# A change to a kernel

A Trainium2 kernel in raw Bass. Each change is traced through the code before it is run; then its result is given, and at the end why.

## The inputs

From the reference program:

~~~python
kernel_name = 'mk_macaron_d2_jaxref_r8_c91a48'
~~~

The reference program's inputs, by name, type and shape:

~~~text
L0_attn_x: float32 [2, 1024, 256]
L0_attn_w_qkv: float32 [6144, 256]
L0_attn_w_out: float32 [256, 2048]
L0_ffn_w_gate_up: float32 [2048, 256]
L0_ffn_w_proj: float32 [256, 1024]
L1_attn_W_Q: float32 [256, 256]
L1_attn_W_K: float32 [256, 256]
L1_attn_W_V: float32 [256, 256]
L1_ffn_gate_w: float32 [8, 256]
L1_ffn_gate_b: float32 [8]
L1_ffn_W1: float32 [8, 128, 256]
L1_ffn_W2: float32 [8, 256, 128]
L1_ffn_W3: float32 [8, 128, 256]
L1_ffn_Ws1: float32 [128, 256]
L1_ffn_Ws2: float32 [256, 128]
L1_ffn_Ws3: float32 [128, 256]
~~~

## The kernel

This version passes the check below. Parts that the changes do not touch are left out, as marked.

~~~python
import math
import numpy as np
import concourse.bass as bass
from concourse import mybir
from concourse.alu_op_type import AluOpType as ALU
B, S, D = 2, 1024, 256
P = 128
TT = S // P
DC = D // P
HALF = 512
NHALF = S // HALF
TPH = HALF // P
# ... lines 13 to 23 left out
def shape_tables():
# ... lines 25 to 40 left out
    xpos = np.stack(rows, 0).transpose(2, 0, 1, 3).astype(f).copy()
# ... lines 42 to 50 left out
    def __init__(self, sem, per_b=0, per_pair=0):
        self.sem, self.per_b, self.per_pair = sem, per_b, per_pair
# ... lines 53 to 55 left out
def build_program(nc, x, w_qkv, w_out, w_gu, w_proj, W_Q, W_K, W_V, gate_w, gate_b, W1, W2, W3, Ws1, Ws2, Ws3,
# ... lines 57 to 70 left out
    ident = sb("ident", [P, P], f32)
# ... lines 72 to 164 left out
    Pm = sb("Pm", [P, 2, S], f32)
    PT_hi = sb("PT_hi", [P, 2, TT, 2 * P], f32r)
    PT_lo = sb("PT_lo", [P, 2, TT, 2 * P], f32r)
    QK_hi = sb("QK_hi", [P, 2, 2, S], f32r)
    QK_lo = sb("QK_lo", [P, 2, 2, S], f32r)
    V_hi = sb("V_hi", [P, TT, 2 * HD], f32r)
    V_lo = sb("V_lo", [P, TT, 2 * HD], f32r)
    aT_hi = sb("aT_hi", [P, 3, DC, 2 * HD], f32r)
    aT_lo = sb("aT_lo", [P, 3, DC, 2 * HD], f32r)
    oT_hi = sb("oT_hi", [P, 2, D], f32r)
    oT_lo = sb("oT_lo", [P, 2, D], f32r)
    O_hi = sb("O_hi", [P, 2, 2 * P], f32r)
    O_lo = sb("O_lo", [P, 2, 2 * P], f32r)
    rp_a = sb("rp_a", [P, 2, HALF], f32)
    rp_q = sb("rp_q", [P, 2, HALF], f32)
    place["at"] = max(place["at"], top_stage)
    rp_s = sb("rp_s", [P, 2, HALF], f32)
    rp_b = sb("rp_b", [P, 2, HALF], f32)
    nmax = sb("nmax", [P, 16], f32)
    nbias = sb("nbias", [P, 16], f32)
    rsum = sb("rsum", [P, 16], f32)
    rinv = sb("rinv", [P, 16], f32)
    early_att = place["at"]
    a_raw = sb("a_raw", [P, 3, 2, D], f32)
    o_raw = sb("o_raw", [P, DC, 2 * HD], f32)
    rope = sb("rope", [P, 2, S], f32)
    top_att = place["at"]
    assert top_stage <= early_att
    assert max(top_setup, top_ffn, top_moe, top_ret, top_att) <= nc.sbuf_usable_end, \
        [t - nc.sbuf_usable_end for t in (top_setup, top_ffn, top_moe, top_ret, top_att)]
    def fl(ap):
        return ap.bitcast(f32)
    FFN_X = [0, TT + HEADS * TT]
    ATT_X = TT
    MOE_X = [FFN_X[1] + TT, FFN_X[1] + TT + NX * TT + TT]
    RET_X = MOE_X[0] + NX * TT
    X_ALL = MOE_X[1] + NX * TT
    LN_X = [FFN_X[0], ATT_X, FFN_X[1], MOE_X[0], RET_X, MOE_X[1]]
    NLN = len(LN_X)
    def x_final(l, t):
        if l in (4, NLN):
            return MOE_X[l // NLN] + TPH * down_no[NX - 1, t // TPH] + t % TPH + 1
        return LN_X[l] - TT + t + 1
    LN_BANKS = {(1, 1): (0, 1), (2, 0): (0, 1)}
    SLOTS = 2 * TT
    FIRST = 2
    MIDDLE = {2: ("v", 2), 3: ("qk", 1, 2), 4: ("qk", 1, 3), 5: ("qk", 1, 0), 6: ("op", 0), 7: ("op", 1), 8: ("qk", 1, 1),
              9: ("op", 2), 10: ("qk", 0, 2), 11: ("op", 3), 12: ("qk", 0, 3), 13: ("qk", 0, 0), 14: ("op", 4), 15: ("op", 5),
              16: ("qk", 0, 1), 17: ("op", 6)}
    BEHIND_PV = {3: ("wo", 0), 7: ("wT", 1), 9: ("wT", 0), 11: ("wT", 2)}
    END = {17: [("v", 0), ("op", 7)]}
    PRE = [("wT", 1), ("wT", 0), ("wT", 2), ("qk", 0, 2), ("qk", 0, 0), ("v", 0), ("qk", 0, 3), ("qk", 0, 1)]
    PRE_BANK = [0, 1, 7, 2, 3, 7, 4, 5]
    PRE_QK = [item for item in PRE if item[0] == "qk"]
# ... lines 219 to 224 stand in the diff
        return [MIDDLE[z]] if not (last and for_next(MIDDLE[z])) else []
    def behind_pv(z, last):
        return [BEHIND_PV[z]] if z in BEHIND_PV and not (last and for_next(BEHIND_PV[z])) else []
    def at_end(z, last):
        return [item for item in END.get(z, []) if not (last and for_next(item))]
    def numbered(last):
        order = [item for z in range(FIRST, SLOTS + FIRST) for item in middle(z, last) + behind_pv(z, last) + at_end(z, last)]
        kinds = [item[0] for item in order]
        return {item: (i, sum(k in ("wo", "wT", "v") for k in kinds[:i]), kinds[:i].count("op")) for i, item in enumerate(order)}
    place, place_last = numbered(False), numbered(True)
    N_SIDE, N_SIDE_LAST = len(place), len(place_last)
    N_OUT = SLOTS // 2
    N_SPLIT, N_SPLIT_LAST = (sum(i[0] in ("wo", "wT", "v") for i in p) for p in (place, place_last))
    PRE_SPLIT = 4
    from contextlib import ExitStack
    ctx = ExitStack()
    with ctx:
        def signal(name, per_b=0, per_pair=0):
            return Signal(ctx.enter_context(nc.semaphore(name)), per_b + per_pair * PAIRS, per_pair)
        two_banks = [ctx.enter_context(nc.psum_tensor(f"banks{i}", [P, 2 * HALF], f32)) for i in range(4)]
        bank = [two_banks[i // 2][:, (i % 2) * HALF:(i % 2 + 1) * HALF] for i in range(8)]
        consts_in = signal("consts_in")
        QUANT = [(0, NG_GU // 2), (NG_GU // 2, NG_GU), (NG_GU, NG)]
        w_in, w_abs, w_bf16, w_sign, quant_step = (
            [signal(f"{n}{i}") for i in range(len(QUANT))] for n in ("w_in", "w_abs", "w_bf16", "w_sign", "quant_step"))
        N_QUANT = 9
        identb_made, gw_split = signal("identb_made"), signal("gw_split")
        setup_T, setup_copied, setup_copied_v = signal("setup_T"), signal("setup_copied"), signal("setup_copied_v")
        x_in = signal("x_in", 16)
        x_out = signal("x_out", 2 * 16)
        x_added = signal("x_added", X_ALL)
        x_added.per_pair = SLOTS
        N_LN_STEPS = 6
        ln_stats, ln_step = signal("ln_stats", NLN * TT), signal("ln_step", NLN * NHALF * N_LN_STEPS)
        ln_var, ln_rstd = signal("ln_var", NLN * NHALF), signal("ln_rstd", NLN * NHALF)
        xn_ready = signal("xn_ready", NLN * TT)
        xT_psum, xT_hi_done, xT_done = (signal(n, NLN * NHALF * DC) for n in ("xT_psum", "xT_hi_done", "xT_done"))
        NS = NHALF * FT
        gate_ready, up_ready, silu_done, h_ready, h_hi_done, h_lo_done, h_sq_done = (
            signal(n, 2 * NS) for n in ("gate_ready", "up_ready", "silu_done", "h_ready", "h_hi_done", "h_lo_done", "h_sq_done"))
        sq_added, SQ_ADDS = signal("sq_added", 2 * NHALF * (FT - 1)), NHALF * (FT - 1)
        down_ready, ms_ready, inv_ready = (signal(n, 2 * TT) for n in ("down_ready", "ms_ready", "inv_ready"))
        moe_in = [signal(f"moe_in{i}", NX * 48) for i in range(2)]
        mo_wT, mo_whi = signal("mo_wT", 2 * NX * 2), signal("mo_whi", 2 * NX * 2)
        mo_wlo = signal("mo_wlo", 2 * NX * 2)
        lgT_psum, lgT_copied = signal("lgT_psum", 2 * NHALF), signal("lgT_copied", 2 * NHALF)
        mo_logits, router_step, router_exp = signal("mo_logits", 2), signal("router_step", 2 * 20), signal("router_exp", 2)
        mo_gate, mo_up, mo_silu, mo_h_ready, mo_hi_done, mo_lo_done = (
            signal(n, 2 * NX * NHALF) for n in ("mo_gate", "mo_up", "mo_silu", "mo_h_ready", "mo_hi_done", "mo_lo_done"))
# ... lines 274 to 293 left out
        s_ready, max_done, bias_done, exp_done, rinv_done = (
            signal(n, 0, SLOTS) for n in ("s_ready", "max_done", "bias_done", "exp_done", "rinv_done"))
        pT_psum, pT_hi_done, pT_lo_done = (signal(n, 0, 2 * SLOTS) for n in ("pT_psum", "pT_hi_done", "pT_lo_done"))
        pv_ready, o_hi_done, o_lo_done = (signal(n, 0, SLOTS // 2) for n in ("pv_ready", "o_hi_done", "o_lo_done"))
# ... lines 298 to 324 left out
        def _(sp):
            sp.dma_start(ident[:], t_ident).then_inc(consts_in.sem, 16)
# ... lines 327 to 399 left out
        def _(pool):
# ... lines 401 to 405 left out
            with pool.Fori(0, B) as b:
# ... lines 407 to 437 left out
                def rope_step(j0, cos_made, pair, r, k):
# ... lines 439 to 444 left out
                    part = QK_hi[:, r, k // 2, half * HALF:(half + 1) * HALF]
                    nc.gpsimd.tensor_tensor(QK_lo[:, r, k // 2, half * HALF:(half + 1) * HALF], rp_q[:, i, :], fl(part),
# ... lines 447 to 494 left out
        def _(act):
            copy = ACT.Copy
# ... lines 497 to 500 left out
            for i, (g0, g1) in enumerate(QUANT):
                raw = raw_gu[:, g0:g1, :] if i < 2 else raw_p[:]
                nc.scalar.activation(q_sign[:, g0:g1, :], raw, ACT.Sign).then_inc(w_sign[i].sem, 1)
                nc.scalar.activation(q_w[:, g0:g1, :], raw, copy).then_inc(w_bf16[i].sem, 1)
            def ln_hi(b, l, half):
                for c in range(DC):
                    act.wait_ge(xT_psum.sem, xT_psum.at(b, l * LN_GROUPS + half * DC + c + 1))
                    nc.scalar.activation(xT_hi[:, c, half * HALF:(half + 1) * HALF], bank[LN_BANKS.get((l, half), (6, 7))[c]],
                                         copy).then_inc(xT_hi_done.sem, 1)
            act.wait_ge(consts_in.sem, 64)
            nc.scalar.activation(identb[:], ident[:], copy).then_inc(identb_made.sem, 1)
            act.wait_ge(setup_T.sem, 1)
            nc.scalar.activation(gwT_hi[:].rearrange("p c e -> p (c e)"), bank[2][:, 0:DC * NE], copy).then_inc(setup_copied.sem, 1)
            ln_hi(0, 0, 0)
            for i, (c, r0) in enumerate(SETUP_GU):
                act.wait_ge(setup_T.sem, 1 + i + 1)
                nc.scalar.activation(WguT[:, c, r0 * P:(r0 + 4) * P], bank[SETUP_BANK[i % 4]].bitcast(bf16)[:, 0:HALF],
                                     copy).then_inc(setup_copied.sem, 1)
            for i in range(1, N_WP, 2):
                act.wait_ge(setup_T.sem, 1 + N_GU + i + 1)
                nc.scalar.activation(WpT[:, 2 * i:2 * i + 2, :].rearrange("p a d -> p (a d)"), bank[SETUP_BANK[i]].bitcast(bf16)[:, 0:HALF],
                                     copy).then_inc(setup_copied.sem, 1)
            with act.Fori(0, B) as b:
                def ffn(f, l):
# ... lines 525 to 530 left out
                    def hi(s):
                        act.wait_ge(h_ready.sem, h_ready.at(b, f * NS + s + 1))
                        nc.scalar.activation(hT_hi[:, s // FT, s % FT, :], ff_h[:, s % 2, :], copy).then_inc(h_hi_done.sem, 1)
                    def square(s):
                        half, ht = s // FT, s % FT
                        if ht > 2:
                            act.wait_ge(sq_added.sem, sq_added.at(b, f * SQ_ADDS + half * (FT - 1) + ht - 2))
                        to = ff_sq[:, s % 2, :] if ht else sq_sum[:, half, 0, :]
                        nc.scalar.activation(to, ff_h[:, s % 2, :], ACT.Square).then_inc(h_sq_done.sem, 1)
                    for s in range(NS):
                        silu(s)
                        if s:
                            hi(s - 1)
                            square(s - 1)
                        if s == 3:
                            ln_hi(b, l, 1)
                        if s == NS - 3:
                            ln_hi(b, l + 1, 0)
                    hi(NS - 1)
                    square(NS - 1)
                    if f == 0:
                        for i in range(PRE_EARLY):
                            first_part(i + 1, None, bank[PRE_BANK[i]], PRE[i])
                    else:
                        expert_weights_hi(0, 0)
                        expert_weights_hi(0, 1)
                def first_part(count, pair, src, item):
                    act.wait_ge(misc_ready.sem, misc_ready.at(b, count, pair))
                    if item[0] == "wo":
                        to = oT_hi[:].rearrange("p r d -> p (r d)")
                    elif item[0] == "wT":
                        to = aT_hi[:, item[1]].rearrange("p c o -> p (c o)")
                    else:
                        to = V_hi[:, 2 * item[1]:2 * item[1] + 2, :].rearrange("p t o -> p (t o)")
                    nc.scalar.activation(to, src, copy).then_inc(misc_hi.sem, 1)
                def v_hi(count, pair, i):
                    act.wait_ge(v_psum.sem, v_psum.at(b, count, pair))
                    nc.scalar.activation(V_hi[:, 2 * i:2 * i + 2, :].rearrange("p t o -> p (t o)"), bank[6],
                                         copy).then_inc(v_hi_done.sem, 1)
                def rope_shift_step(count, j0, pair, k, src):
                    i = j0 % 2
                    act.wait_ge(misc_ready.sem, misc_ready.at(b, count, pair))
                    if j0 >= 2:
                        act.wait_ge(rope_b.sem, rope_b.at(b, j0 - 1, pair))
                    nc.scalar.activation(rp_s[0:64, i, :], src[64:128, :], copy).then_inc(rope_shift.sem, 1)
                    nc.scalar.activation(rp_s[64:128, i, :], src[0:64, :], copy).then_inc(rope_shift.sem, 1)
                def rope_hi(j0, pair, r, k):
                    act.wait_ge(rope_sum.sem, rope_sum.at(b, j0 + 1, pair))
                    half = k % 2
                    nc.scalar.activation(QK_hi[:, r, k // 2, half * HALF:(half + 1) * HALF], rp_q[:, j0 % 2, :],
                                         copy).then_inc(qk_hi.sem, 1)
                def exponentials(z, n):
                    act.wait_ge(bias_done.sem, bias_done.at(b, z + 1, n))
# ... lines 584 to 595 stand in the diff
                        count = len(PRE) + work[item][0] + 1
                        if item[0] == "qk":
                            rope_shift_step(count, 4 + QK_ORDER.index(item), n, item[2], bank[7])
                        elif item[0] != "op":
                            first_part(count, n, bank[7], item)
                    waiting = None
                    for z in range(FIRST, SLOTS + FIRST):
# ... lines 603 to 609 stand in the diff
                            rope_hi(4 + QK_ORDER.index(waiting), n, waiting[1], waiting[2])
                        if z in PV_AT:
                            w = PV_AT[z]
                            act.wait_ge(pv_ready.sem, pv_ready.at(b, w + 1, n))
                            nc.scalar.activation(O_hi[:, w % 2, :], bank[6][:, 0:2 * P], copy).then_inc(o_hi_done.sem, 1)
                        if z == SLOTS + FIRST - 1 and last:
                            ln_hi(b, 2, 0)
# ... lines 617 to 623 stand in the diff
                        for item in at_end(z, last):
                            side_work(item)
                            if item == ("v", 0):
                                v_hi(3, n, 1)
                        if z == FIRST:
                            v_hi(2, n, 3)
                def attention():
                    def ahead(i):
                        item = PRE[i]
                        if item[0] == "qk":
                            rope_shift_step(i + 1, PRE_QK.index(item), None, item[2], bank[PRE_BANK[i]])
                        else:
                            first_part(i + 1, None, bank[PRE_BANK[i]], item)
                    ahead(2)
                    ahead(3)
                    ahead(4)
                    ahead(5)
                    ln_hi(b, 1, 1)
                    rope_hi(0, None, 0, PRE_QK[0][2])
                    rope_hi(1, None, 0, PRE_QK[1][2])
                    ahead(6)
                    v_hi(1, None, 1)
                    rope_hi(2, None, 0, PRE_QK[2][2])
                    ahead(7)
                    for z in range(FIRST):
                        exponentials(z, None)
                    rope_hi(3, None, 0, PRE_QK[3][2])
                    probs_hi(0, None)
                    with act.Fori(0, PAIRS - 1) as n:
                        attention_pair(n, False)
                    attention_pair(PAIRS - 1, True)
                def expert_weights_hi(m, e):
                    n = 2 * (m * NX + e)
                    act.wait_ge(mo_wT.sem, mo_wT.at(b, n + 1))
                    nc.scalar.activation(w13_hi[:, e % LAG].rearrange("p a c i -> p (a c i)"), bank[6], copy).then_inc(mo_whi.sem, 1)
                    act.wait_ge(mo_wT.sem, mo_wT.at(b, n + 2))
                    nc.scalar.activation(w2_hi[:, e % LAG, :], bank[7][:, 0:D], copy).then_inc(mo_whi.sem, 1)
                def experts(m, l):
                    def silu_hi(e, half):
                        i = up_no[e, half]
                        u = m * len(UPS) + i
                        act.wait_ge(mo_gate.sem, mo_gate.at(b, u + 1))
                        if i >= 2:
                            act.wait_ge(mo_h_ready.sem, mo_h_ready.at(b, u - 1))
                        nc.scalar.activation(mo_s[:, i % 2, :], bank[2 * (i % 2)], ACT.Silu).then_inc(mo_silu.sem, 1)
                        act.wait_ge(mo_h_ready.sem, mo_h_ready.at(b, u + 1))
                        nc.scalar.activation(mT_hi[:, e % LAG, half * HALF:(half + 1) * HALF], mo_h[:, i % 2, :],
                                             copy).then_inc(mo_hi_done.sem, 1)
                    def logits_copy(half):
                        act.wait_ge(lgT_psum.sem, lgT_psum.at(b, m * NHALF + half + 1))
                        nc.scalar.activation(lgT[:, half * HALF:(half + 1) * HALF], bank[4 + half][0:NE, :], copy).then_inc(lgT_copied.sem, 1)
# ... lines 675 to 695 left out
                def retention_weights_hi(part):
                    act.wait_ge(ret_in.sem, ret_in.at(b, 16 * 3))
                    nc.scalar.activation(r_hi[:, part].rearrange("p c o -> p (c o)"), r_raw[:, part].rearrange("p c o -> p (c o)"),
                                         copy).then_inc(r_hi_done.sem, 1)
                def retention_weights_rotated(part):
                    act.wait_ge(r_lo_done.sem, r_lo_done.at(b, 2))
                    of, to = ((r_hi, r_rot_hi), (r_lo, r_rot_lo))[part]
                    for m in range(2):
                        src = fl(of[:, m]).rearrange("p c (i two) -> p c i two", two=2)
                        dst = to[:, m].rearrange("p c (i two) -> p c i two", two=2)
                        nc.scalar.activation(dst[:, :, :, 0], src[:, :, :, 1], copy, scale=-1.0).then_inc(r_rot_done.sem, 1)
                        nc.scalar.activation(dst[:, :, :, 1], src[:, :, :, 0], copy).then_inc(r_rot_done.sem, 1)
                def retention(l):
                    def q_hi(k):
                        m, oc, half = RET_QK[k]
                        act.wait_ge(r_sum.sem, r_sum.at(b, k + 1))
                        nc.scalar.activation(rq_hi[:, m, oc, half * HALF:(half + 1) * HALF], ra_[:, k % 2, :], copy).then_inc(r_qhi.sem, 1)
                    def v_hi(t):
                        act.wait_ge(r_v_ready.sem, r_v_ready.at(b, t + 1))
                        nc.scalar.activation(rv_hi[:, t, :], bank[4 + t % 4][:, 0:D], copy).then_inc(r_vhi.sem, 1)
# ... lines 716 to 726 left out
                    for i, (nh, mt, c0) in enumerate(RET_STEPS):
# ... lines 728 to 730 left out
                        nc.scalar.activation(at_hi[:, mt, c0:], ra_[:, i % 2, c0:], copy).then_inc(r_athi.sem, 1)
# ... lines 732 to 741 left out
        def _(dve):
# ... lines 743 to 778 left out
            def part(i, n, q):
# ... lines 780 to 784 left out
            for i in range(len(QUANT)):
                dve.wait_ge(w_abs[i].sem, 1)
                nc.vector.tensor_reduce(part(i, 0, q_sum), part(i, 0, q_abs), AX, ALU.add).then_inc(quant_step[i].sem, 1)
            for i in range(len(QUANT)):
                nc.vector.tensor_scalar(part(i, 0, q_scale), part(i, 1, q_sum), 1.0 / GROUP, None, ALU.mult).then_inc(quant_step[i].sem, 1)
            for i in range(len(QUANT)):
                nc.vector.tensor_scalar(part(i, 0, q_scale2), part(i, 2, q_scale), 1e-8, None, ALU.max).then_inc(quant_step[i].sem, 1)
            for i in range(len(QUANT)):
                nc.vector.tensor_scalar(part(i, 0, q_thr), part(i, 3, q_scale2), 0.5 + 1 / 512, None, ALU.mult).then_inc(quant_step[i].sem, 1)
# ... lines 794 to 797 left out
            def mask(i):
                nc.vector.tensor_tensor(part(i, 0, q_mask), part(i, 0, q_abs), over_groups(part(i, 4, q_thr)),
                                        ALU.is_gt).then_inc(quant_step[i].sem, 1)
            def size(i):
                nc.vector.tensor_tensor(part(i, 0, q_size), part(i, 5, q_mask), over_groups(part(i, 0, q_scale2)),
                                        ALU.mult).then_inc(quant_step[i].sem, 1)
            def signed(i):
                dve.wait_ge(w_sign[i].sem, 1)
                nc.vector.tensor_tensor(part(i, 0, q_what), part(i, 6, q_size), part(i, 0, q_sign), ALU.mult).then_inc(quant_step[i].sem, 1)
            def difference(i):
                dve.wait_ge(w_bf16[i].sem, 1)
                nc.vector.tensor_tensor(part(i, 0, q_diff), part(i, 7, q_what), part(i, 0, q_w), ALU.subtract).then_inc(quant_step[i].sem, 1)
            def straight_through(i):
                nc.vector.tensor_tensor(part(i, 0, q_out), part(i, 0, q_w), part(i, 8, q_diff), ALU.add).then_inc(quant_step[i].sem, 1)
# ... lines 812 to 832 left out
            with dve.Fori(0, B) as b:
# ... lines 834 to 879 left out
                                expert_weights_lo(0, 1)
                    ln_variance(b, l, 1)
                    for s in range(NS):
                        product(s)
                        if s:
                            lo(s - 1)
                        if s == 0:
                            ln_normalise(b, l, 1)
                        if s == 3:
                            ln_lo(b, l, 1)
                        if s == FT + 1:
                            down(0)
                            ln_variance(b, l + 1, 0)
                        if s == FT + 2:
                            ln_normalise(b, l + 1, 0)
                        if s == NS - 3:
                            ln_lo(b, l + 1, 0)
                    lo(NS - 1)
                    if f == 0:
                        for i in range(PRE_EARLY):
                            second_part(i + 1, None, bank[PRE_BANK[i]], PRE[i])
                    else:
                        expert_weights_lo(0, 0)
                    down(1)
                def second_part(made, pair, src, item):
                    dve.wait_ge(misc_hi.sem, misc_hi.at(b, made, pair))
                    if item[0] == "wo":
                        to, of = (x[:].rearrange("p r d -> p (r d)") for x in (oT_lo, oT_hi))
                    elif item[0] == "wT":
                        to, of = (x[:, item[1]].rearrange("p c o -> p (c o)") for x in (aT_lo, aT_hi))
                    else:
                        to, of = (x[:, 2 * item[1]:2 * item[1] + 2, :].rearrange("p t o -> p (t o)") for x in (V_lo, V_hi))
                    nc.vector.tensor_tensor(to, src, fl(of), ALU.subtract).then_inc(misc_read.sem, 1)
                def v_lo(count, pair, i):
                    dve.wait_ge(v_hi_done.sem, v_hi_done.at(b, count, pair))
                    to, of = (x[:, 2 * i:2 * i + 2, :].rearrange("p t o -> p (t o)") for x in (V_lo, V_hi))
                    nc.vector.tensor_tensor(to, bank[6], fl(of), ALU.subtract).then_inc(v_lo_done.sem, 1)
                def rope_cos(j0, pair, k, src):
                    half = k % 2
                    dve.wait_ge(rope_shift.sem, rope_shift.at(b, 2 * (j0 + 1), pair))
                    nc.vector.tensor_tensor(rp_a[:, j0 % 2, :], src, rope[:, 0, half * HALF:(half + 1) * HALF],
                                            ALU.mult).then_inc(misc_read.sem, 1)
                def maximum(z, n):
                    q = z % SLOTS
                    dve.wait_ge(s_ready.sem, s_ready.at(b, z + 1, n))
                    nc.vector.tensor_reduce(nmax[:, q:q + 1], two_banks[z % 2][:], AX, ALU.max,
                                            negate=True).then_inc(max_done.sem, 1)
                    dve.wait_ge(max_done.sem, max_done.at(b, z + 1, n))
                    nc.vector.tensor_scalar(nbias[:, q:q + 1], nmax[:, q:q + 1], SM_SCALE, None, ALU.mult).then_inc(bias_done.sem, 1)
                def sum_inverse(z, n):
# ... lines 930 to 940 stand in the diff
                    for j in range(2):
                        q = 2 * w + j
                        t = q % TT
                        nc.vector.scalar_tensor_tensor(X[:, t, :], bank[7][:, j * D:(j + 1) * D], rinv[:, q:q + 1],
                                                       X[:, t, :], ALU.mult, ALU.add).then_inc(x_added.sem, 1)
                        if last and q >= TT:
                            ln_statistics(b, 2, t)
                def attention_pair(n, last):
                    work = place_last if last else place
                    def side_work(item):
                        if item[0] == "qk":
                            rope_cos(4 + QK_ORDER.index(item), n, item[2], bank[7])
                        elif item[0] == "op":
                            add_head(item[1], len(PRE) + work[item][0] + 1, n, last)
                        else:
                            second_part(PRE_SPLIT + work[item][1] + 1, n, bank[7], item)
                    for z in range(FIRST, SLOTS + FIRST):
                        if z < SLOTS or not last:
                            maximum(z, n)
                        if z - 1 < SLOTS or not last:
                            sum_inverse(z - 1, n)
                        for item in middle(z, last):
                            side_work(item)
                        if z in PV_AT:
                            w = PV_AT[z]
                            dve.wait_ge(o_hi_done.sem, o_hi_done.at(b, w + 1, n))
                            nc.vector.tensor_tensor(O_lo[:, w % 2, :], bank[6][:, 0:2 * P], fl(O_hi[:, w % 2, :]),
                                                    ALU.subtract).then_inc(o_lo_done.sem, 1)
                        if z == SLOTS + FIRST - 1 and last:
                            ln_lo(b, 2, 0)
# ... lines 971 to 977 stand in the diff
                            ln_normalise(b, 2, 0)
                        for item in at_end(z, last):
                            side_work(item)
                            if item == ("v", 0):
                                v_lo(3, n, 1)
                        if z == FIRST:
                            v_lo(2, n, 3)
                def attention():
                    def ahead(i):
                        item = PRE[i]
                        if item[0] == "qk":
                            rope_cos(PRE_QK.index(item), None, item[2], bank[PRE_BANK[i]])
                        else:
                            second_part(1 + sum(before[0] != "qk" for before in PRE[:i]), None, bank[PRE_BANK[i]], item)
                    def rope_add(j):
                        dve.wait_ge(misc_read.sem, misc_read.at(b, PRE.index(PRE_QK[j]) + 1))
                        dve.wait_ge(rope_b.sem, rope_b.at(b, j + 1))
                        if j >= 2:
                            dve.wait_ge(qk_lo.sem, qk_lo.at(b, j - 1))
                        nc.vector.tensor_tensor(rp_q[:, j % 2, :], rp_a[:, j % 2, :], rp_b[:, j % 2, :], ALU.add).then_inc(rope_sum.sem, 1)
                    def rope_lo(j):
                        _, r, k = PRE_QK[j]
                        part = (slice(None), r, k // 2, slice(k % 2 * HALF, (k % 2 + 1) * HALF))
                        dve.wait_ge(qk_hi.sem, qk_hi.at(b, j + 1))
                        nc.vector.tensor_tensor(QK_lo[part], rp_q[:, j % 2, :], fl(QK_hi[part]), ALU.subtract).then_inc(qk_lo.sem, 1)
                    ln_variance(b, 1, 1)
                    ahead(2)
                    ln_normalise(b, 1, 1)
                    ahead(3)
                    ahead(4)
                    ln_lo(b, 1, 1)
                    rope_add(0)
                    rope_add(1)
                    ahead(5)
                    rope_lo(0)
                    rope_lo(1)
                    ahead(6)
                    rope_add(2)
                    rope_lo(2)
                    v_lo(1, None, 1)
                    ahead(7)
                    for z in range(FIRST):
                        maximum(z, None)
                    rope_add(3)
                    rope_lo(3)
                    sum_inverse(0, None)
                    probs_lo(0, None)
                    with dve.Fori(0, PAIRS - 1) as n:
                        attention_pair(n, False)
                    attention_pair(PAIRS - 1, True)
# ... lines 1028 to 1125 left out
                def retention_weights_lo(part):
                    dve.wait_ge(r_hi_done.sem, r_hi_done.at(b, part + 1))
                    nc.vector.tensor_tensor(r_lo[:, part].rearrange("p c o -> p (c o)"), r_raw[:, part].rearrange("p c o -> p (c o)"),
                                            fl(r_hi[:, part].rearrange("p c o -> p (c o)")), ALU.subtract).then_inc(r_lo_done.sem, 1)
# ... lines 1130 to 1208 left out
        def _(pe):
# ... lines 1210 to 1214 left out
            def transpose_x(b, l, half):
                for c in range(DC):
                    for j in range(TPH):
# ... lines 1218 to 1220 left out
                        last = nc.tensor.transpose(bank[LN_BANKS.get((l, half), (6, 7))[c]][:, j * P:(j + 1) * P],
                                                   XN[:, t, c * P:(c + 1) * P], ident[:])
                    last.then_inc(xT_psum.sem, 1)
            pe.wait_ge(consts_in.sem, 64)
            for c in range(DC):
                last = nc.tensor.transpose(bank[2][:, c * NE:(c + 1) * NE], gw_raw[:, c * P:(c + 1) * P], ident[0:NE, 0:NE])
# ... lines 1227 to 1246 left out
            with pe.Fori(0, B) as b:
# ... lines 1248 to 1302 left out
                        for i in range(PRE_EARLY):
                            weights(PRE[i][1], bank[PRE_BANK[i]])
                    else:
                        x_ready(l + 1, 0)
                        expert_weights(0, 0)
                    down(1)
                def weights(m, to):
                    for c in range(DC):
                        for r in range(2):
                            last = nc.tensor.transpose(to[:, (c * 2 + r) * P:(c * 2 + r + 1) * P],
                                                       a_raw[:, m, r, c * P:(c + 1) * P], ident[:])
                    last.then_inc(misc_ready.sem, 1)
                def out_weights():
                    for r in range(2):
                        for c in range(DC):
                            last = nc.tensor.transpose(bank[7][:, r * D + c * P:r * D + (c + 1) * P],
                                                       o_raw[:, c, r * HD:(r + 1) * HD], ident[:])
                    last.then_inc(misc_ready.sem, 1)
                def project(r, k, to):
                    m, half = k // 2, k % 2
                    cols, head = slice(half * HALF, (half + 1) * HALF), slice(r * HD, (r + 1) * HD)
                    for c in range(DC):
                        last = split3(to, aT_hi[:, m, c, head], aT_lo[:, m, c, head], xT_hi[:, c, cols], xT_lo[:, c, cols],
                                      c == 0, c == DC - 1)
                    last.then_inc(misc_ready.sem, 1)
                def values(i, to, ready):
                    for t in (2 * i, 2 * i + 1):
                        rows = slice(t * P, (t + 1) * P)
                        for c in range(DC):
                            last = split3(to[:, t % 2 * 2 * HD:(t % 2 + 1) * 2 * HD], xT_hi[:, c, rows], xT_lo[:, c, rows],
                                          aT_hi[:, 2, c, :], aT_lo[:, 2, c, :], c == 0, c == DC - 1)
                    last.then_inc(ready.sem, 1)
                def out_project(w):
                    r = w // (TT // 2)
                    for j in range(2):
                        q = slice(j * P, (j + 1) * P)
                        last = split3(bank[7][:, j * D:(j + 1) * D], O_hi[:, w % 2, q], O_lo[:, w % 2, q], oT_hi[:, r, :], oT_lo[:, r, :],
                                      True, True)
                    last.then_inc(misc_ready.sem, 1)
                QK_READY = {0: 3, TPH: 4, TT: 7, TT + TPH: 8, SLOTS: 8 + 3}
                def scores_of(z, n):
                    r, q = z % SLOTS // TT, slice(z % TT * P, (z % TT + 1) * P)
                    if z in QK_READY:
                        pe.wait_ge(qk_lo.sem, qk_lo.at(b, QK_READY[z], n))
                    if z >= 2:
                        pe.wait_ge(exp_done.sem, exp_done.at(b, z - 1, n))
                    for half in range(NHALF):
                        if z < FIRST and n is None and half == 0:
                            continue
                        cols = slice(half * HALF, (half + 1) * HALF)
# ... lines 1353 to 1368 stand in the diff
                    def side_work(item):
                        at, _, outs = work[item]
                        pe.wait_ge(misc_read.sem, misc_read.at(b, len(PRE) + at - outs, n))
                        pe.wait_ge(x_added.sem, x_added.at(b, ATT_X + 2 * outs, n))
                        if item[0] == "wo":
                            pe.wait_ge(o_in.sem, o_in.at(b, 16, n))
                            out_weights()
                        elif item[0] == "wT":
                            pe.wait_ge(a_in.sem, a_in.at(b, 2 * 48, n))
                            weights(item[1], bank[7])
                        elif item[0] == "qk":
                            project(item[1], item[2], bank[7])
                        elif item[0] == "v":
                            values(item[1], bank[7], misc_ready)
                        else:
                            pe.wait_ge(o_lo_done.sem, o_lo_done.at(b, item[1] + 1, n))
                            out_project(item[1])
                    def times_v(w):
                        hw = slice(w // (TT // 2) * HD, (w // (TT // 2) + 1) * HD)
                        if w:
                            pe.wait_ge(o_lo_done.sem, o_lo_done.at(b, w, n))
                        else:
                            pe.wait_ge(v_lo_done.sem, v_lo_done.at(b, 2, n))
                            pe.wait_ge(misc_read.sem, misc_read.at(b, len(PRE) + 1, n))
                        for kt in range(TT):
                            if kt % 4 == 0:
                                pe.wait_ge(pT_lo_done.sem, pT_lo_done.at(b, 4 * w + 3 + kt // 4, n))
                            done = split3(bank[6][:, 0:2 * P], V_hi[:, kt, hw], V_lo[:, kt, hw], PT_hi[:, w % 2, kt, :], PT_lo[:, w % 2, kt, :],
                                          kt == 0, kt == TT - 1)
                        done.then_inc(pv_ready.sem, 1)
                    for z in range(FIRST, SLOTS + FIRST):
                        if z < SLOTS or not last:
                            scores_of(z, n)
                        for item in middle(z, last):
                            side_work(item)
                        if z in PV_AT:
                            times_v(PV_AT[z])
                        if z == SLOTS + FIRST - 1 and last:
                            transpose_x(b, 2, 0)
# ... lines 1408 to 1414 stand in the diff
                                pe.wait_ge(o_lo_done.sem, o_lo_done.at(b, SLOTS // 2, n))
                                values(1, bank[6], v_psum)
                        if z == FIRST:
                            pe.wait_ge(v_lo_done.sem, v_lo_done.at(b, 1, n))
                            values(3, bank[6], v_psum)
                def attention(l):
                    x_ready(l, 0)
                    for i, item in enumerate(PRE):
                        if i < PRE_EARLY:
                            continue
                        if 3 <= i <= 4:
                            pe.wait_ge(x_added.sem, x_added.at(b, ATT_X + i - 4))
                        if 3 <= i <= 5:
                            pe.wait_ge(misc_read.sem, misc_read.at(b, i - 2))
                        if item[0] == "wT":
                            weights(item[1], bank[PRE_BANK[i]])
                        elif item[0] == "qk":
                            project(item[1], item[2], bank[PRE_BANK[i]])
                        else:
                            values(item[1], bank[PRE_BANK[i]], misc_ready)
                        if i == 5:
                            pe.wait_ge(misc_read.sem, misc_read.at(b, PRE_EARLY))
                            transpose_x(b, l, 1)
                            values(1, bank[6], v_psum)
                            x_ready(l, 1)
                    pe.wait_ge(qk_lo.sem, qk_lo.at(b, 2))
                    for z in range(FIRST):
                        q, cols = slice(z * P, (z + 1) * P), slice(0, HALF)
                        split3(two_banks[z][:, cols], QK_hi[:, 0, 0, q], QK_lo[:, 0, 0, q], QK_hi[:, 0, 1, cols], QK_lo[:, 0, 1, cols], True, True)
                    for z in range(FIRST):
                        scores_of(z, None)
                    transpose_probs(0, None)
                    with pe.Fori(0, PAIRS - 1) as n:
                        attention_pair(n, False)
                    attention_pair(PAIRS - 1, True)
                def expert_weights(m, e):
                    n = m * NX + e
                    pe.wait_ge(moe_in[n % 2].sem, moe_in[n % 2].at(b, 48 * (n // 2 + 1)))
                    if e:
                        pe.wait_ge(mo_wlo.sem, mo_wlo.at(b, 2 * n))
                    for a in range(2):
                        for c in range(DC):
                            last = nc.tensor.transpose(bank[6][:, (a * DC + c) * EI:(a * DC + c + 1) * EI],
                                                       moe_raw[:, n % 2, a, c * P:(c + 1) * P], ident[:])
                    last.then_inc(mo_wT.sem, 1)
                    for c in range(DC):
                        last = nc.tensor.transpose(bank[7][:, c * P:(c + 1) * P], moe_raw[:, n % 2, 2, c * EI:(c + 1) * EI], ident[:])
                    last.then_inc(mo_wT.sem, 1)
                def experts(m, l):
                    def up(e, half):
# ... lines 1465 to 1482 left out
                    def down(e, half):
                        n = 2 * down_no[e, half]
                        pe.wait_ge(mo_lo_done.sem, mo_lo_done.at(b, m * len(UPS) + up_no[e, half] + 1))
                        for i in range(2):
                            if n:
                                pe.wait_ge(x_added.sem, x_added.at(b, MOE_X[m] + 2 * (n + i - 1)))
                            elif i == 0:
# ... lines 1490 to 1505 left out
                    def logits_back():
                        for t in range(TT):
                            last = nc.tensor.transpose(bank[4][:, t * NE:(t + 1) * NE], lgT[:, t * P:(t + 1) * P], ident[0:NE, 0:NE])
# ... lines 1509 to 1529 left out
                def retention(l):
# ... lines 1531 to 1561 left out
                    def mix(t):
# ... lines 1563 to 1565 left out
                        elif t < TPH + 2:
# ... lines 1567 to 1626 left out
~~~

## The check

Each version is built for the chip and then run in the instruction-level simulator with its race detector on. The run must end, and the outputs must be finite and agree with the reference within bounds. A version can fail by a data race, a semaphore race, a deadlock, NaN or inf, wrong values, a read of memory that it has not written, or a refusal by the build. The simulator fills memory that was never written with NaN and refuses most reads of bytes that still belong to an earlier tile.

## Change 1, to the kernel above

~~~diff
--- before.py
+++ after.py
@@ -219,6 +219,8 @@
     PRE_EARLY = 2
     QK_ORDER = [("qk", 1, k) for k in (2, 3, 0, 1)] + [("qk", 0, k) for k in (2, 3, 0, 1)]
     PV_AT = {3 + 2 * w: w for w in range(SLOTS // 2)}
+    def probs_bank(z, last):
+        return 2 if last and z == SLOTS - 1 else 4
     def for_next(item):
         return item[0] == "wT" or item[:2] in (("qk", 0), ("v", 0))
     def middle(z, last):
@@ -584,12 +586,12 @@
                     q = z % SLOTS
                     nc.scalar.activation(Pm[:, z % 2, :], two_banks[z % 2][:], ACT.Exp, bias=nbias[:, q:q + 1],
                                          scale=SM_SCALE, accum_out=rsum[:, q:q + 1]).then_inc(exp_done.sem, 1)
-                def probs_hi(z, n):
+                def probs_hi(z, n, last=False):
                     w = z // 2
                     for g in range(2):
                         act.wait_ge(pT_psum.sem, pT_psum.at(b, 2 * z + g + 1, n))
                         nc.scalar.activation(PT_hi[:, w % 2, 4 * g:4 * g + 4, z % 2 * P:(z % 2 + 1) * P],
-                                             bank[4 + g].rearrange("p (k q) -> p k q", k=4), copy).then_inc(pT_hi_done.sem, 1)
+                                             bank[probs_bank(z, last) + g].rearrange("p (k q) -> p k q", k=4), copy).then_inc(pT_hi_done.sem, 1)
                 def attention_pair(n, last):
                     work = place_last if last else place
                     def side_work(item):
@@ -603,7 +605,7 @@
                         for item in middle(z, last):
                             side_work(item)
                         if z % 2 == 0 and z - 1 < SLOTS:
-                            probs_hi(z - 1, n)
+                            probs_hi(z - 1, n, last)
                         if z < SLOTS or not last:
                             exponentials(z, n)
                         if waiting and waiting[2] < 2:
@@ -617,7 +619,7 @@
                         for item in behind_pv(z, last):
                             side_work(item)
                         if z % 2 and (z - 1 < SLOTS or not last):
-                            probs_hi(z - 1, n)
+                            probs_hi(z - 1, n, last)
                         if waiting and waiting[2] >= 2:
                             rope_hi(4 + QK_ORDER.index(waiting), n, waiting[1], waiting[2])
                         waiting = MIDDLE[z] if MIDDLE[z][0] == "qk" and MIDDLE[z] in work else None
@@ -930,11 +932,11 @@
                     q = z % SLOTS
                     dve.wait_ge(exp_done.sem, exp_done.at(b, z + 1, n))
                     nc.vector.reciprocal(rinv[:, q:q + 1], rsum[:, q:q + 1]).then_inc(rinv_done.sem, 1)
-                def probs_lo(z, n):
+                def probs_lo(z, n, last=False):
                     for g in range(2):
                         dve.wait_ge(pT_hi_done.sem, pT_hi_done.at(b, 2 * z + g + 1, n))
                         part = (slice(None), z // 2 % 2, slice(4 * g, 4 * g + 4), slice(z % 2 * P, (z % 2 + 1) * P))
-                        nc.vector.tensor_tensor(PT_lo[part], bank[4 + g].rearrange("p (k q) -> p k q", k=4),
+                        nc.vector.tensor_tensor(PT_lo[part], bank[probs_bank(z, last) + g].rearrange("p (k q) -> p k q", k=4),
                                                 fl(PT_hi[part]), ALU.subtract).then_inc(pT_lo_done.sem, 1)
                 def add_head(w, ready, n, last):
                     dve.wait_ge(misc_ready.sem, misc_ready.at(b, ready, n))
@@ -971,7 +973,7 @@
                         for item in behind_pv(z, last):
                             side_work(item)
                         if z - 1 < SLOTS or not last:
-                            probs_lo(z - 1, n)
+                            probs_lo(z - 1, n, last)
                         if z == SLOTS - 1 and last:
                             ln_variance(b, 2, 0)
                         if z == SLOTS and last:
@@ -1353,16 +1355,16 @@
                         last = split3(two_banks[z % 2][:, cols], QK_hi[:, r, 0, q], QK_lo[:, r, 0, q],
                                       QK_hi[:, r, 1, cols], QK_lo[:, r, 1, cols], True, True)
                     last.then_inc(s_ready.sem, 1)
-                def transpose_probs(z, n):
+                def transpose_probs(z, n, last_pair=False):
                     pe.wait_ge(exp_done.sem, exp_done.at(b, z + 1, n))
                     for g in range(2):
                         if z == 0:
                             pe.wait_ge(misc_read.sem, misc_read.at(b, len(PRE)))
-                        else:
+                        elif probs_bank(z, last_pair) == 4:
                             pe.wait_ge(pT_lo_done.sem, pT_lo_done.at(b, 2 * (z - 1) + g + 1, n))
                         for k in range(4):
                             kt = 4 * g + k
-                            last = nc.tensor.transpose(bank[4 + g][:, k * P:(k + 1) * P], Pm[:, z % 2, kt * P:(kt + 1) * P], ident[:])
+                            last = nc.tensor.transpose(bank[probs_bank(z, last_pair) + g][:, k * P:(k + 1) * P], Pm[:, z % 2, kt * P:(kt + 1) * P], ident[:])
                         last.then_inc(pT_psum.sem, 1)
                 def attention_pair(n, last):
                     work = place_last if last else place
@@ -1408,7 +1410,7 @@
                         for item in behind_pv(z, last):
                             side_work(item)
                         if z - 1 < SLOTS or not last:
-                            transpose_probs(z - 1, n)
+                            transpose_probs(z - 1, n, last)
                         for item in at_end(z, last):
                             side_work(item)
                             if item == ("v", 0):
~~~

### Trace

1. The hunks, in order.
- Builder scope: adds `probs_bank(z, last)`, which gives 2 only for `last` and z = 15 (SLOTS = 2·8 = 16), otherwise 4.
- Scalar engine: `probs_hi` gains `last` and reads `bank[probs_bank(z, last) + g]`. Two calls in `attention_pair` pass `last`.
- Vector engine: `probs_lo` changes in the same way, with one call changed.
- Tensor engine: `transpose_probs` gains `last_pair` and its transposes write `bank[probs_bank(...) + g]`. The wait on `pT_lo_done` becomes conditional on bank 4. One call changes.
- Touched: PSUM banks 2, 3, 4 and 5, and semaphores `pT_psum`, `pT_hi_done`, `pT_lo_done`. No new buffer and no new increment.

2. Do all three engines choose the same bank for each z?
- Pre-loop calls `transpose_probs(0, None)`, `probs_hi(0, None)` and `probs_lo(0, None)` use the default False, so bank 4.
- Inside the Fori, `attention_pair(n, False)` gives 4 for z = 1..16.
- In `attention_pair(PAIRS - 1, True)`, loop z runs 2..17. The PE call passes z-1 = 1..15, because `if z - 1 < SLOTS or not last` drops 16.
- The vector call carries the same guard. The scalar engine calls at even z with `z - 1 < SLOTS` (z-1 = 1, 3, .., 15) and at odd z with `z - 1 < SLOTS or not last` (2, 4, .., 14).
- All three therefore meet z = 15 once with `last` True, at loop z = 16, and use banks 2 and 3. The banks agree.

3. Names. Inside `transpose_probs` the local `last = nc.tensor.transpose(...)` would shadow a parameter called `last`, but the parameter is `last_pair`. `probs_bank(z, last_pair)` is evaluated before and after that assignment with an unchanged argument. In `probs_hi` and `probs_lo` nothing rebinds `last`. `probs_bank` is defined beside `PV_AT`, ahead of the engine bodies. Closed.

4. Who holds banks 2 and 3 when transposes of z = 15 begin?
- `two_banks[z % 2]` for z = 15 is `two_banks[1]`, that is banks 2 and 3. Scores 15 are written there by PE at loop z = 15.
- The vector engine reads them in `maximum(15)`, and the scalar engine in `exponentials(15)`: `nc.scalar.activation(Pm[:, z % 2, :], two_banks[z % 2][:], ...)`.
- The transposes start with `pe.wait_ge(exp_done.sem, exp_done.at(b, z + 1, n))`, count 16 of this pair, raised by that activation on completion.
- `exponentials(15)` itself waits `bias_done` 16, which the vector engine raises after waiting `max_done` 16. Hence the maximum read is also finished.
- Both readers are covered before the first write to bank 2, and the same wait covers bank 3 for g = 1.

5. Does any later score product want these banks? In the last pair `if z < SLOTS or not last: scores_of(z, n)` stops at z = 15, so scores 17 (which would use banks 2 and 3) is never issued. `maximum` and `exponentials` carry the same guard. In the non-last pairs z = 17 does write banks 2 and 3, but there the helper keeps z = 15 in bank 4. The `last` test is what makes this sound.

6. The removed wait: `pT_lo_done.at(b, 2*14 + g + 1)` = 29 and 30 protected banks 4 and 5 from being overwritten while `probs_lo(14)` reads them. With z = 15 in banks 2 and 3, nothing in that call writes 4 or 5. Could a later PE write reach them before `probs_lo(14)` ends?
- At loop z = 17 `middle` gives ("op", 6), which writes bank 7 behind its own `misc_read`, `x_added` and `o_lo_done` waits.
- Then `times_v(7)` writes bank 6 and waits `pT_lo_done.at(b, 4*7 + 3 + kt // 4, n)`: 31 at kt = 0 and 32 at kt = 4. Count 31 follows 29 and 30 on the one queue of the vector engine.
- Everything PE issues after `times_v(7)` is behind `probs_lo(14)` and `probs_lo(15)`.

7. Does the removed wait matter for PT buffers? z = 15 belongs to w = 7, `w % 2` = 1, columns 128:256. z = 14 uses the same w with columns 0:128.
- `probs_hi(15)` may now run while `probs_lo(14)` still reads `PT_hi` columns 0:128. The ranges are disjoint.
- The last PE reader of slot 1 was `times_v(5)`, issued at loop z = 13, before the transposes of 14 and 15. The Trainium skill's TensorE page states that MATMULs complete in program order, so the `pT_psum` increment that `probs_hi` waits for comes after it.
- `PT_lo` for z = 15 is written after waiting `pT_hi_done` 31 or 32, which follows the same `pT_psum`, so `times_v(5)` is finished for it too.

8. Bank collision in the new overlap. The Trainium skill's PSUM page says any two engines on one bank and quadrant at once is an error.
- PE writes bank 2 (g = 0), then bank 3 (g = 1). The scalar engine reads bank 2 after `pT_psum` 31, when PE may be in bank 3: different banks.
- The vector engine reads bank 2 after `pT_hi_done` 31, when the scalar engine has left it and may be in bank 3. Then bank 3 after `pT_hi_done` 32.
- A late `probs_lo(14)` reads banks 4 and 5, while PE is in 2 and 3. No pair meets.

9. Who writes banks 2 and 3 next? Only PE writes gate and up products there, if at all; those lines are left out. They are issued after the last pair, thus after `times_v(7)` waited for 32, meaning `probs_lo(15)` g = 1 has read bank 3. The scalar reads precede it through `pT_hi_done`. `transpose_x(b, 2, 0)` uses `LN_BANKS[(2, 0)]` = banks 0 and 1, also after `times_v(7)` at z = 17; exp 14 left them before exp 15 counted 16. Closed without the unseen lines.

10. Did the removed wait shield something else by passing on vector progress? At loop z = 16 of the last pair, `MIDDLE[16]` is ("qk", 0, 1), filtered by `for_next`, so no side work comes before the transposes. PE reads only `Pm[:, 1, :]` and `ident` there, `Pm` written by exp 15 under the `exp_done` wait. O_hi, O_lo, bank 6 and bank 7 keep explicit waits (`o_lo_done` 7 for `times_v(7)`).

11. Semaphores. `pT_psum` still rises twice per z by PE alone, and its total per pair is 32. The scalar wait for 31 cannot be met by an earlier increment. The waits are lower bounds and counts are unchanged, so the next b finds the same totals. One wait fewer cannot add a cycle: exp 15 needs scores 15, already issued at loop z = 15.

12. Legality and stale values. The new transposes are f32 `[P, P]` outputs at `k*P` inside one 512-element bank, as in bank 4. Four blocks fill all 512 columns, so no score remains to be read. The PSUM page notes that repeated first flags for packed transposes do no harm, as nothing accumulates. The vector op has one PSUM input and `PT_hi` in SBUF.

13. Weighing. No fault was found. The riskiest new access is the transpose into bank 2 for z = 15 over scores 15, closed by `exp_done.at(b, z + 1, n)`. The early release of banks 4 and 5 is closed by the `pT_lo_done` wait in `times_v(7)`. The forecast is a pass.

Verdict before the run: it passes the check (chance of passing: 95 in 100).

### Result

The version passed the check.

## Why change 1 passed

A near version failed with a data race:

~~~text
PsumBankConflict: PSUM bank conflict (core 0): Activation READ(banks2) and the earlier DVE READ(banks2) both use PSUM bank 5, partitions 0-31, and nothing orders them: the earlier instruction is DVE instruction #272 and engine Activation is only synchronized with DVE instructions through #271.
Prior Instruction I-4816 : DVE TensorTensor wait:S[pT_hi_done]>=R[DVE_tmp_4813] out=[dt.float32r@PT_lo_137_set+3072:[[4096, 128], [256, 4], [1, 128]]] in=[dt.float32@banks2_set+512:[[1024, 128], [1, 512]], dt.float32@PT_hi_136_set+3072:[[4096, 128], [256, 4], [1, 128]]] op=AluOpType.subtract  update:S[pT_lo_done]++1
[cut]
~~~

From that version to this one:

~~~diff
--- before.py
+++ after.py
@@ -1356,14 +1356,14 @@
                                       QK_hi[:, r, 1, cols], QK_lo[:, r, 1, cols], True, True)
                     last.then_inc(s_ready.sem, 1)
-                def transpose_probs(z, n, last=False):
+                def transpose_probs(z, n, last_pair=False):
                     pe.wait_ge(exp_done.sem, exp_done.at(b, z + 1, n))
                     for g in range(2):
                         if z == 0:
                             pe.wait_ge(misc_read.sem, misc_read.at(b, len(PRE)))
-                        elif probs_bank(z, last) == 4:
+                        elif probs_bank(z, last_pair) == 4:
                             pe.wait_ge(pT_lo_done.sem, pT_lo_done.at(b, 2 * (z - 1) + g + 1, n))
                         for k in range(4):
                             kt = 4 * g + k
-                            last = nc.tensor.transpose(bank[probs_bank(z, last) + g][:, k * P:(k + 1) * P], Pm[:, z % 2, kt * P:(kt + 1) * P], ident[:])
+                            last = nc.tensor.transpose(bank[probs_bank(z, last_pair) + g][:, k * P:(k + 1) * P], Pm[:, z % 2, kt * P:(kt + 1) * P], ident[:])
                         last.then_inc(pT_psum.sem, 1)
                 def attention_pair(n, last):
~~~

It could most easily have broken in the name that selects the bank. `transpose_probs` rebinds `last` at `last = nc.tensor.transpose(...)`, and its parameter is `last_pair`, so `probs_bank(z, last_pair)` keeps its value through both loops.

In the near version the parameter was `last`. In a pair that is not the last, at z = 15, the first transpose goes to bank 4. Then `last` holds an instruction, which the code treats as true, so the helper returns 2. For g = 1 the wait on `pT_lo_done` count 30 is skipped and the transposes go to bank 3, while `probs_hi(15)` still reads banks 4 and 5.

That wait had ordered `probs_lo(14)` before the `pT_psum` increment that releases the scalar read of bank 5. The message shows the two readers of bank 5. The DVE output offset 3072 is 2048 (slot 1) plus 1024 (g = 1) with column 0, which fits z = 14; the pair being z = 14 and 15 is likely, since the Activation instruction is cut off. The rule, from the message and the PSUM page, is that two engines on one bank and quadrant must be ordered, reads included.

In this version z = 15 of the last pair uses banks 2 and 3 on all three engines. `exp_done.at(b, z + 1, n)` guards the scores there.

The trace in hindsight. The forecast was right. Step 3 decided it: the trace saw that `last = nc.tensor.transpose(...)` would shadow a parameter called `last`. Steps 4, 6 and 8 close the bank handover. Recounted: 29 and 30 for the removed wait, 31 and 32 in `times_v(7)`, 16 for exp 15; all hold. Step 9's remark on who next writes banks 2 and 3 leans on left-out lines, though its ordering argument rests on `times_v(7)`. The pass settles, for the simulator, that dropping the `pT_lo_done` wait in the last pair leaves no unordered pair; it says nothing about a chip.

To carry over. When a new parameter selects a buffer or gates a wait, check that no assignment in the same function rebinds its name, in particular between loop trips. For a skipped wait, list what it also ordered between the other engines.
